# A change to a kernel

A Trainium2 kernel in raw Bass. Each change is traced through the code before it is run; then its result is given, and at the end why.

## The inputs

From the reference program:

~~~python
kernel_name = 'mk_decoder_postln_d2_seqx_r4_89a94b'
~~~

The reference program's inputs, by name, type and shape:

~~~text
x: float32 [8, 256, 512]
ctx_2048: float32 [8, 256, 512]
L0_attn_w_qkv: float32 [1536, 512]
L0_attn_w_out: float32 [512, 512]
L0_xattn_Wq: float32 [512, 512]
L0_xattn_bq: float32 [512]
L0_xattn_Wkv: float32 [512, 1024]
L0_xattn_bkv: float32 [1024]
L0_xattn_Wp: float32 [512, 512]
L0_xattn_bp: float32 [512]
L0_ffn_W0: float32 [2048, 512]
L0_ffn_bias0: float32 [2048]
L0_ffn_W1: float32 [512, 2048]
L0_ffn_bias1: float32 [512]
L1_attn_W_in: float32 [512, 1024]
L1_attn_conv_w: float32 [512, 512, 4]
L1_attn_conv_b: float32 [512]
L1_attn_W_x: float32 [512, 160]
L1_attn_W_dt: float32 [128, 512]
L1_attn_b_dt: float32 [512]
L1_attn_A_log: float32 [512, 16]
L1_attn_D: float32 [512]
L1_attn_W_out: float32 [512, 512]
L1_xattn_Wq: float32 [512, 512]
L1_xattn_Wg: float32 [512, 512]
L1_xattn_bg: float32 [512]
L1_xattn_Wkv: float32 [1024, 512]
L1_xattn_Wo: float32 [512, 512]
L1_ffn_gate: float32 [8, 512]
L1_ffn_expert_bias: float32 [8]
L1_ffn_w1: float32 [8, 256, 512]
L1_ffn_w2: float32 [8, 512, 256]
L1_ffn_w3: float32 [8, 256, 512]
L1_ffn_shared_w1: float32 [256, 512]
L1_ffn_shared_w2: float32 [512, 256]
L1_ffn_shared_w3: float32 [256, 512]
~~~

## The kernel

This version passes the check below. Parts that the changes do not touch are left out, as marked.

~~~python
from contextlib import ExitStack
import concourse.bass as bass
from concourse import mybir
F32 = mybir.dt.float32
F16 = mybir.dt.float16
BF16 = mybir.dt.bfloat16
I16 = mybir.dt.int16
U8 = mybir.dt.uint8
ALU = mybir.AluOpType
ACT = mybir.ActivationFunctionType
AX = mybir.AxisListType
P = 128
B, S, D = 8, 256, 512
T = B * S
TT = T // P
TB = S // P
# ... lines 17 to 24 left out
ONE = 1
class Chain:
    def __init__(self, eng, sem, per=0, turn=0):
        self.eng, self.sem, self.per, self.turn, self.n = eng, sem, per, turn, 0
# ... lines 29 to 64 left out
def flat(a):
    return a.rearrange("p a b -> p (a b)")
# ... lines 67 to 70 left out
def transpose_tokens(pe, dst, src, ident):
    for t in range(TB):
        for c in range(KD):
            ins = pe.transpose(dst[:, c, t * P:(t + 1) * P], src[:, t, c * P:(c + 1) * P], ident[:, :])
# ... lines 75 to 103 left out
def both_stored(stored, count):
    def wait(eng):
        for s in (0, 1):
            eng.wait_ge(stored[s], ONE + 16 * count)
    return wait
class Phase:
    def __init__(self, nc, name, side):
        self.nc, self.name, self.side = nc, name, side
        self.stack, self.scratch, self.sems = ExitStack(), ExitStack(), []
        self.late_vector = self.late_pool = self.late_sync = lambda eng: None
# ... lines 114 to 119 left out
    def sb(self, name, shape, dt=F32):
        return self.stack.enter_context(self.nc.sbuf_tensor(f"{self.name}_{name}", shape, dt, side=self.side))
# ... lines 122 to 125 left out
    def sem(self, name, start=ONE):
        self.sems.append(self.nc.alloc_semaphore(name=f"{self.name}_{name}"))
        if start:
            self.nc.gpsimd.sem_inc(self.sems[-1], start)
        return self.sems[-1]
# ... lines 131 to 136 left out
        for sem in self.sems:
# ... lines 138 to 147 left out
def self_attention(nc, A, x_in, x_out):
    K, V, Y, Q = range(4)
    TURNS = 3 * KD + TB
    with Phase(nc, "sa", "left") as p:
# ... lines 152 to 155 left out
        x_loaded = p.sem("x_loaded"); res_loaded = p.sem("res_loaded"); stored = p.sem("stored")
# ... lines 157 to 160 left out
        oT_ps = p.sem("oT_ps"); oT_sb = p.sem("oT_sb"); y_done = p.sem("y_done")
        chain_s = p.sem("chain_s"); chain_n = p.sem("chain_n"); chain_y = p.sem("chain_y"); v_waited = p.sem("v_waited")
        def finish(eng):
            eng.wait_ge(stored, ONE + 16 * B)
        def shifted(v, n):
# ... lines 166 to 169 left out
            ins.then_inc(chain_y, 1)
            v.wait_ge(chain_y, ONE + n)
            v.tensor_scalar(ln.shifted[:, :], ln.moments[:, :, 1], EPS, None, ALU.add).then_inc(ln.shifted_ready, 1)
            v.wait_ge(ln.rstd_ready, ONE + n)
            v.wait_ge(stored, ONE + 16 * (n - 1))
# ... lines 175 to 177 left out
            ins.then_inc(y_done, 1)
# ... lines 179 to 183 left out
        def late_sync(sp):
            sp.wait_ge(y_done, ONE + B)
            sp.dma_start(tokens(x_out, B - 1), y_out[:, :, :]).then_inc(stored, 16)
        p.finish, p.late_vector, p.late_pool, p.late_sync = finish, late_vector, late_pool, late_sync
        behind, ahead = yield p
        w_qkv = [p.sb(f"w_{name}", [P, KD, D]) for name in "qkv"]
        w_out = p.sb("w_out", [P, KD, D])
        ident = p.sb("ident", [P, P])
# ... lines 192 to 235 left out
        def _(sp):
            sp.dma_start(ident[:, :], A["ident"]).then_inc(consts, 16)
# ... lines 238 to 241 left out
            sp.dma_start(w_out[:, :, :], tiled(A["w_outT"])).then_inc(wo_loaded, 16)
            def step(n, s, post, back, after, later):
                if post:
                    sp.wait_ge(y_done, ONE + n - 1)
# ... lines 246 to 249 left out
                if post and not (isinstance(n, int) and n == B):
                    sp.wait_ge(y_done, ONE + n)
                    sp.dma_start(tokens(x_out, n - 1), y_out[:, :, :]).then_inc(stored, 16)
                if isinstance(n, int) and n == B - 3:
                    ahead.fetch_values(sp)
                if isinstance(n, int) and n == B - 2:
                    ahead.fetch(sp)
                    sp.wait_ge(stored, ONE + 32)
# ... lines 258 to 263 left out
        def _(pe):
            pe.wait_ge(consts, ONE + 16)
            def step(n, s, post, back, after, later):
# ... lines 267 to 277 left out
                def turned(j, i, src):
                    pe.wait_ge(tp_sb, ONE + turn(n, j, i))
                    for r in range(HQ):
                        ins = pe.transpose(tp[:, r, :], src(r), ident[:, :])
# ... lines 282 to 298 left out
                def quarter(use, i, there):
# ... lines 300 to 326 left out
                    else:
                        src, w = (xT[1 - s], w_qkv[2]) if use == V else (oT[1 - s], w_out)
# ... lines 329 to 369 left out
        def _(act):
# ... lines 371 to 380 left out
            def step(n, s, post, back, after, later):
                def keep(use, i):
# ... lines 383 to 388 left out
                    act.activation(out, src, ACT.Copy).then_inc(wide_free[i], 1)
# ... lines 390 to 398 left out
                for j, use in enumerate((K, V, Y, Q)):
# ... lines 400 to 411 left out
                    if back:
# ... lines 413 to 415 left out
                        act.activation(oT[s][:, j, :], oT_psum[:, :], ACT.Copy).then_inc(oT_sb, 1)
            run(act, step)
        @block.vector
        def _(v):
# ... lines 420 to 428 left out
            def maxima(n, s, j):
                v.wait_ge(sc_read, ONE + n * KD + j + 1)
                v.tensor_reduce(top[:, :, 0], masked[j % 2][:, :, 0:P], AX.X, ALU.max)
                v.tensor_reduce(top[:, :, 1], masked[j % 2][:, :, P:], AX.X, ALU.max).then_inc(chain_s, 1)
                v.wait_ge(chain_s, ONE + n * KD + j + 1)
# ... lines 434 to 491 left out
def cross_projections(nc, A, x_in, keep):
    MOVES = 1 + TB * H // 8
    with Phase(nc, "xp", "right") as p:
# ... lines 495 to 516 left out
        def fetch(sp):
            sp.dma_start(keep.ident[:, :], A["ident"]).then_inc(consts, 16)
# ... lines 519 to 521 left out
        def fetch_values(sp):
            sp.dma_start(b_v[:, :], A["L0_xattn_bkv"][D:2 * D].rearrange("(k p) -> p k", p=P),
                         allow_slow_non_contiguous=True).then_inc(b_v_loaded, 16)
# ... lines 525 to 527 left out
        def load_x(sp, n, s):
            sp.dma_start(x[s][:, :, :], tokens(x_in, n)).then_inc(x_loaded[s], 16)
        def load_c(sp, n, s):
            sp.dma_start(cT[s][:, :, :], tiled(A["ctxT"])[:, :, bass.ds(n * S, S)]).then_inc(c_loaded[s], 16)
        def fetch_inputs(sp):
            for s in (0, 1):
                load_x(sp, s, s)
# ... lines 535 to 537 left out
        behind, ahead = yield p
# ... lines 539 to 568 left out
        def _(sp):
            behind.late_sync(sp)
            behind.finish(sp)
            def load(n, s):
# ... lines 573 to 577 left out
                load_x(sp, n, s)
# ... lines 579 to 590 left out
        def _(pe):
            pe.wait_ge(consts, ONE + 48)
            def move(n, s, first, last):
                for u in range(first, last):
# ... lines 595 to 601 left out
                    else:
# ... lines 603 to 605 left out
                        for j in range(8):
                            ins = pe.transpose(flat(bank[:, :, :])[0:3 * HD, j * P:(j + 1) * P],
# ... lines 608 to 615 left out
            def step(n, s, has_move):
# ... lines 617 to 629 left out
                for t in range(TB):
                    for c in range(KD):
                        ins = pe.transpose(as_tiles[:, c, t * P:(t + 1) * P], x[s][:, t, c * P:(c + 1) * P],
                                           keep.ident[:, :])
# ... lines 634 to 666 left out
        def _(act):
            act.wait_ge(consts, ONE + 48)
            act.activation(keep.ident_b[:, :], keep.ident[:, :], ACT.Copy).then_inc(ident_b_ready, 1)
            def move_out(n, s, start, end):
                if start == 0:
                    act.wait_ge(kept, ONE + n * 32)
                for u in range(start, end):
                    act.wait_ge(moved, ONE + n * MOVES + u + 1)
                    bank = vt_ps[(n_banks(s) + u) % 2]
                    if u == 0:
                        ins = act.activation(flat(qT[:, :, :]), flat(bank[:, :, :]), ACT.Copy)
                    else:
                        t, first = (u - 1) // 2, (u - 1) % 2 * 8
                        ins = act.activation(kT[:, first:first + 8, t * P:(t + 1) * P],
                                             flat(bank[:, :, :])[0:3 * HD, :].rearrange("p (h c) -> p h c", c=P), ACT.Copy)
                    ins.then_inc(move_read, 1)
            def step(n, s, has_move):
# ... lines 684 to 688 left out
                act.activation(flat(xT[:, :, :]), flat(wide[0][:, :, :]), ACT.Copy).then_inc(xT_sb, 1)
# ... lines 690 to 693 left out
            for i in range(B):
                act.wait_ge(vt_ready, ONE + i + 1)
                act.activation(ahead.v_int[:, i * TB:(i + 1) * TB, :].rearrange("p t d -> p (t d)"),
                               vt_ps[i % 2][:, :, :].rearrange("p t d -> p (t d)"), ACT.Copy, scale=WHOLE)\
# ... lines 698 to 700 left out
        def _(v):
            behind.late_vector(v)
# ... lines 703 to 757 left out
        def _(g):
            behind.late_pool(g)
# ... lines 760 to 784 left out
def cross_heads(nc, keep):
    with Phase(nc, "xh", "left") as p:
# ... lines 787 to 807 left out
        behind, ahead = yield p
# ... lines 809 to 933 left out
        def _(v):
            def finish(h, s):
                chain = Chain(v, chain_o, 2, h)
                v.wait_ge(exp_done, ONE + (h + 1) * 2 * TT)
                chain(v.tensor_tensor(both[:, :], total[s][:, 0, :], total[s][:, 1, :], ALU.add))
                chain(v.reciprocal(inv[:, :], both[:, :]))
                chain.end()
                v.wait_ge(tile_done, ONE + (h + 1) * TT)
                v.tensor_tensor(ahead.o[:, :, bass.ds(h * HD, HD)], o[:, :, :], each(inv[:, :], HD), ALU.mult)\
                    .then_inc(o_read, 1)
            def body(h, s, first, last):
                for t in range(TT):
# ... lines 946 to 952 left out
                    if t == LAG + 1 and not first:
                        finish(h - 1, (s - 1) % SLOTS)
            heads(v, body)
            finish(H - 1, (H - 1) % SLOTS)
# ... lines 957 to 1003 left out
def cross_output(nc, A, x_in, x_out, keep):
    with Phase(nc, "xo", "right") as p:
# ... lines 1006 to 1013 left out
        stored = [p.sem(f"stored{s}") for s in (0, 1)]
        oT_ps = p.sem("oT_ps"); oT_sb = p.sem("oT_sb"); y_ps = p.sem("y_ps"); y_read = p.sem("y_read")
        xb_ready = p.sem("xb_ready"); y_done = p.sem("y_done"); chain_v = p.sem("chain_v")
        def load_x(sp, n):
            sp.dma_start(x[n % 2][:, :, :], tokens(x_in, n)).then_inc(x_loaded[n % 2], 16)
        def fetch_piece(sp, i):
# ... lines 1020 to 1023 left out
            else:
                load_x(sp, i - KD - 1)
# ... lines 1026 to 1034 left out
        def scaled(v, n, chain):
            s = n % 2
            v.wait_ge(ln.rstd_ready, ONE + n + 1)
            if n >= 2:
                v.wait_ge(stored[s], ONE + 16 * (n // 2))
# ... lines 1040 to 1042 left out
            ins.then_inc(y_done, 1)
# ... lines 1044 to 1051 left out
        def store(sp, n):
            sp.wait_ge(y_done, ONE + n + 1)
            sp.dma_start(tokens(x_out, n), y_out[n % 2][:, :, :]).then_inc(stored[n % 2], 16)
        def late_sync(sp):
            store(sp, B - 1)
        p.fetch_piece, p.pieces, p.o, p.finish = fetch_piece, KD + 3, heads_out, both_stored(stored, B // 2)
        p.late_vector, p.late_pool, p.late_sync = late_vector, late_pool, late_sync
        behind, ahead = yield p
# ... lines 1060 to 1064 left out
        def _(sp):
            ahead.fetch(sp)
            for n in range(B):
                if n >= 1 and n + 1 < B:
                    sp.wait_ge(y_done, ONE + n)
                    load_x(sp, n + 1)
# ... lines 1071 to 1074 left out
                if n == 2:
                    sp.wait_ge(stored[0], ONE + 16)
# ... lines 1077 to 1093 left out
        def _(pe):
            pe.wait_ge(w_loaded, ONE + 16 * (KD + 1))
            def transposes(n):
                if n >= 2:
                    pe.wait_ge(oT_sb, ONE + n - 1)
                for t in range(TB):
                    for c in range(KD):
                        ins = pe.transpose(oT_psum[n % 2][:, c, t * P:(t + 1) * P],
                                           heads_out[:, n * TB + t, c * P:(c + 1) * P], keep.ident[:, :])
                ins.then_inc(oT_ps, 1)
            transposes(0)
            for n in range(B):
# ... lines 1106 to 1108 left out
                if n >= 2:
                    pe.wait_ge(y_read, ONE + n - 1)
                to_tokens(pe, y_psum[n % 2], oT[n % 2], w).then_inc(y_ps, 1)
        @block.scalar
        def _(act):
            def bring(n):
# ... lines 1115 to 1117 left out
                for m in range(KD):
                    ins = act.activation(oT[n % 2][:, m, :], oT_psum[n % 2][:, m, :], ACT.Copy,
# ... lines 1120 to 1129 left out
        def _(v):
            for n in range(B):
# ... lines 1132 to 1136 left out
                v.sem_inc(y_read, 1)
# ... lines 1138 to 1145 left out
def gelu_ffn(nc, A, x_in, x_out):
# ... lines 1147 to 1149 left out
    with Phase(nc, "gf", "left") as p:
# ... lines 1151 to 1156 left out
        ident = p.sb("ident", [P, P])
# ... lines 1158 to 1166 left out
        stored = [p.sem(f"stored{s}") for s in (0, 1)]
        xT_ps = p.sem("xT_ps"); xT_sb = p.sem("xT_sb"); hid_ps = p.sem("hid_ps"); hid_sb = p.sem("hid_sb")
        y_ps = p.sem("y_ps"); y_read = p.sem("y_read"); y_done = p.sem("y_done"); chain_v = p.sem("chain_v")
        chunks = [(w0, A["W0T"], c) for c in range(KD)] + [(w1, A["W1T"], c) for c in range(KD)]
        rests = [rest[:, :], y_out[:, :, :, :].rearrange("p s t d -> p (s t d)")]
        def part(w, c, i):
            return flat(w[i][:, :, :])[:, c * CHUNK:(c + 1) * CHUNK]
        def fetch(sp):
            sp.dma_start(ident[:, :], A["ident"]).then_inc(consts, 16)
            sp.dma_start(b1[:, :], over_partitions(A["L0_ffn_bias1"], D)).then_inc(consts, 16)
            sp.dma_start(b0[:, :], A["L0_ffn_bias0"].rearrange("(k p) -> p k", p=P),
                         allow_slow_non_contiguous=True).then_inc(consts, 16)
# ... lines 1179 to 1189 left out
        def top(act, i):
            w, _, c = chunks[i]
            act.wait_ge(w_loaded[i % 2], ONE + 16 * (i // 2) + 16)
            act.activation(part(w, c, 0), whole[i % 2][:, :], ACT.Copy).then_inc(top_ready, 1)
# ... lines 1194 to 1199 left out
        def middle(act, i):
            w, _, c = chunks[i]
            act.wait_ge(rest_ready, ONE + i + 1)
            act.activation(part(w, c, 1), rests[i % 2], ACT.Copy).then_inc(mid_ready, 1)
# ... lines 1204 to 1209 left out
        p.finish = both_stored(stored, B // 2)
        def normalised(v, chain, n, s):
            return normalise(v, chain, y_out[:, s, :, :], y_out[:, s, :, :], ln, n).then_inc(y_done, 1)
# ... lines 1213 to 1219 left out
        def late_sync(sp):
            sp.wait_ge(y_done, ONE + B)
            sp.dma_start(tokens(x_out, B - 1), y_out[:, 1, :, :]).then_inc(stored[1], 16)
        p.late_vector, p.late_pool, p.late_sync = late_vector, late_pool, late_sync
        behind, ahead = yield p
# ... lines 1225 to 1243 left out
        def _(sp):
            behind.late_sync(sp)
            behind.finish(sp)
# ... lines 1247 to 1250 left out
            def store(pair, s):
                sp.wait_ge(y_done, ONE + pair * 2 + s + 1)
                sp.dma_start(tokens(x_out, pair * 2 + s), y_out[:, s, :, :]).then_inc(stored[s], 16)
            def fetch_ahead():
                ahead.fetch(sp)
                sp.wait_ge(stored[0], ONE + 16)
# ... lines 1257 to 1259 left out
        def _(g):
            behind.late_pool(g)
            inverse_roots(g, ln, B - 1)
        @block.tensor
        def _(pe):
            pe.wait_ge(consts, ONE + 48)
            def turn_input(n, s):
                pe.wait_ge(x_loaded[s], ONE + (n - s) * 8 + 16)
                pe.wait_ge(xT_sb, ONE + n)
                transpose_tokens(pe, as_features(xT_psum), x[s], ident).then_inc(xT_ps, 1)
            def step(n, s, more):
# ... lines 1271 to 1283 left out
                if more:
                    turn_input(n + 1, 1 - s)
                pe.wait_ge(split, ONE + 2 * KD)
                pe.wait_ge(y_read, ONE + n)
# ... lines 1288 to 1298 left out
        def _(act):
            def turned(n):
                act.wait_ge(xT_ps, ONE + n + 1)
                act.wait_ge(hid_ps, ONE + n * HALVES)
                act.activation(flat(xT[:, :, :]), flat(xT_psum[:, :, :]), ACT.Copy).then_inc(xT_sb, 1)
            def step(n, s, more):
# ... lines 1305 to 1312 left out
                if more:
# ... lines 1314 to 1319 left out
        def _(v):
            for i in range(p.inside, len(chunks)):
                remainder(v, i)
            behind.late_vector(v)
            for i in range(p.inside, len(chunks)):
                lowest(v, i)
            def step(pair, s, last):
# ... lines 1327 to 1330 left out
                v.sem_inc(y_read, 1)
                v.wait_ge(stored[s], ONE + pair * 16)
# ... lines 1333 to 1344 left out
def state_space(nc, A, x_in, x_out, hold):
# ... lines 1346 to 1356 left out
    with Phase(nc, "ss", "right") as p:
# ... lines 1358 to 1362 left out
        w_out = p.sb("w_out", [P, KD, D])
        ident = p.sb("ident", [P, P])
# ... lines 1365 to 1372 left out
        x_loaded = p.sem("x_loaded"); res_loaded = p.sem("res_loaded"); stored = p.sem("stored")
# ... lines 1374 to 1378 left out
        y_done = p.sem("y_done"); offset_ready = p.sem("offset_ready"); chain_y = p.sem("chain_y"); waited = p.sem("waited")
        v_waited = p.sem("v_waited")
        ctx_here = [p.sem(f"ctx_here{i}") for i in (0, 1)]; keys_ready = p.sem("keys_ready")
        def fetch(sp):
            sp.dma_start(ident[:, :], A["ident"]).then_inc(consts, 16)
            sp.dma_start(w_in[:, :, :], tiled(A["L1_attn_W_in"])).then_inc(w_loaded, 16)
            for tile, name in ((b_conv, "L1_attn_conv_b"), (b_dt, "L1_attn_b_dt"), (skip, "L1_attn_D")):
                sp.dma_start(tile[:, :], A[name].rearrange("(k p) -> p k", p=P),
                             allow_slow_non_contiguous=True).then_inc(consts, 16)
# ... lines 1388 to 1391 left out
            sp.dma_start(w_out[:, :, :], tiled(A["L1_attn_W_out"])).then_inc(rest_loaded, 16)
        def fetch_inputs(sp):
            sp.dma_start(x[:, :, :], tokens(x_in, 0)).then_inc(x_loaded, 16)
        def finish(eng):
            eng.wait_ge(stored, ONE + 16 * B)
        def seen(v, t):
            v.bn_stats(ln.stats[:, t, :], y[:, t, :]).then_inc(ln.stats_seen, 1)
        def shifted(v, n):
# ... lines 1400 to 1403 left out
            ins.then_inc(chain_y, 1)
            v.wait_ge(chain_y, ONE + n)
            v.tensor_scalar(ln.shifted[:, :], ln.moments[:, :, 1], EPS, None, ALU.add).then_inc(ln.shifted_ready, 1)
        def late_vector(v):
# ... lines 1408 to 1413 left out
            ins.then_inc(y_done, 1)
        def late_pool(g):
            inverse_root(g, ln, B - 1)
        def late_sync(sp):
            sp.wait_ge(y_done, ONE + B)
            sp.dma_start(tokens(x_out, B - 1), y[:, :, :]).then_inc(stored, 16)
        p.fetch, p.fetch_inputs, p.finish = fetch, fetch_inputs, finish
        p.late_vector, p.late_pool, p.late_sync = late_vector, late_pool, late_sync
        behind, ahead = yield p
# ... lines 1423 to 1438 left out
        hold.kv = [flat(a[:, :, :])[:, 0:KD * SUMMED] for a in (delta[0], du[0])]
# ... lines 1440 to 1448 left out
        by_tokens = lambda a: flat(a[:, :, :]).rearrange("p (t d) -> p t d", t=TB)
        early_ctx, early_exp, early_relu = xT, by_tokens(soft), by_tokens(xs[0])
        b_dram = nc.dram_tensor("ss_states", [2, N * S], F32, kind="Internal").ap()
# ... lines 1452 to 1476 left out
        def _(sp):
            behind.late_sync(sp)
            behind.finish(sp)
            def step(q, s, post, back, mid, front):
# ... lines 1481 to 1488 left out
                if post:
                    if not (static and n == 1):
                        sp.wait_ge(stored, ONE + 16 * (n - 1))
# ... lines 1492 to 1495 left out
                if mid:
                    slot = b_dram[(1 - s):(2 - s), :]
# ... lines 1498 to 1500 left out
                    sp.dma_start(slot.rearrange("o (n t) -> (o n) t", t=S), b_rows[:, :]).then_inc(b_out, 16)
# ... lines 1502 to 1504 left out
                    sp.dma_start(flat(b_all[1 - s][:, :, :]), slot.to_broadcast([P, N * S])).then_inc(b_in, 16)
# ... lines 1506 to 1509 left out
                if back:
# ... lines 1511 to 1514 left out
                    sp.dma_start(flat(held[:, :, :]), flat(xs[s][:, :, :])).then_inc(held_in, 16)
# ... lines 1516 to 1518 left out
                if post and not (static and n == B):
                    sp.wait_ge(y_done, ONE + n)
                    sp.dma_start(tokens(x_out, n - 1), y[:, :, :]).then_inc(stored, 16)
            run(sp, step)
        @block.tensor
        def _(pe):
            pe.wait_ge(consts, ONE + 80)
            pe.wait_ge(w_loaded, ONE + 16)
            def step(q, s, post, back, mid, front):
# ... lines 1528 to 1538 left out
                def turn(q, s, k):
                    c = chunk_of(q, s, k)
                    pe.wait_ge(scanned, ONE + c + 1)
                    for t in range(TB):
# ... lines 1543 to 1545 left out
                        for m in range(KD):
                            ins = pe.transpose(turned[r][:, m * P:(m + 1) * P], state[k % RING][:, m, t * P:(t + 1) * P],
                                               ident[:, :])
# ... lines 1549 to 1559 left out
                def blocks(out, src, t):
                    for c in range(KD):
                        ins = pe.transpose(out[:, c * P:(c + 1) * P], src[:, t, c * P:(c + 1) * P], ident[:, :])
                    return ins
                def y_half(t, j):
                    out = fill(j)
                    for c in range(KD):
                        pe.matmul(out[:, :], outT[:, c, t * P:(t + 1) * P], w_out[:, c, :], start=(c == 0), stop=False)
                    for c in range(KD):
                        ins = pe.matmul(out[:, c * P:(c + 1) * P], held[:, c, t * P:(t + 1) * P], ident[:, :],
# ... lines 1570 to 1764 left out
        def _(act):
            act.wait_ge(consts, ONE + 80)
            act.activation(flat(a[:, :, :]), flat(a[:, :, :]), ACT.Exp).then_inc(a_exp, 1)
            def step(q, s, post, back, mid, front):
# ... lines 1769 to 1789 left out
                def copy(out, src, j):
                    act.activation(out, src, ACT.Copy).then_inc(freed[place(s, j)], 1)
# ... lines 1792 to 1806 left out
                for k in range(N):
# ... lines 1808 to 1831 left out
                    if static and n == B - 1:
# ... lines 1833 to 1835 left out
                        elif k == 2:
                            early_features(1, X_T)
                            act.activation(by_blocks(early_val)[:, :, P:], spread(ones[:, :], TB * KD), ACT.Copy)
# ... lines 1839 to 1854 left out
                    if k == 8 and mid:
# ... lines 1856 to 1858 left out
                        act.activation(dt[:, :], src[:, 0:S], ACT.Copy)
                        copy(b_rows[:, :], src[0:N, S:2 * S], DT_B)
                        src = wait_filled(act, q, s, C_T)
                        copy(flat(c_t[1 - s][:, :, :]), src[:, 0:TB * N], C_T)
                    if k == 10 and mid:
# ... lines 1864 to 1873 left out
                        act.activation(flat(soft[:, :, :]), flat(soft[:, :, :]), ACT.Exp, scale=-1.0).then_inc(exp_z, 1)
                        act.wait_ge(exp_z, ONE + n + 2)
                        act.activation(flat(soft[:, :, :]), flat(soft[:, :, :]), ACT.Ln, bias=1.0).then_inc(ln_z, 1)
# ... lines 1877 to 1887 left out
                    if k == 13 and post and not (static and n == B):
# ... lines 1889 to 1892 left out
                        ins.then_inc(y_done, 1)
# ... lines 1894 to 1899 left out
        def _(g):
            behind.late_pool(g)
# ... lines 1902 to 1904 left out
            for m in range(KD):
                ins = g.tensor_scalar(diag[:, m, :], ident[:, :], skip[:, m:m + 1], None, ALU.mult)
            ins.then_inc(diag_ready, 1)
            def step(q, s, post, back, mid, front):
# ... lines 1909 to 1921 left out
                for k in range(N):
                    if k == 2 and post:
# ... lines 1924 to 1929 left out
                        g.tensor_tensor(flat(acc[1 - s][:, :, :]), flat(acc[1 - s][:, :, :]), flat(gate[1 - s][:, :, :]),
# ... lines 1931 to 1946 left out
        def _(v):
            behind.late_vector(v)
# ... lines 1949 to 1954 left out
            v.tensor_scalar(flat(a[:, :, :]), flat(a[:, :, :]), -1.0, None, ALU.mult).then_inc(a_ready, 1)
            def step(q, s, post, back, mid, front):
                n = q * 2 + s
                static = isinstance(q, int)
                def scan(k):
# ... lines 1960 to 1962 left out
                    v.tensor_tensor_scan(flat(state[k % RING][:, :, :]), flat(decay[k % RING][:, :, :]),
                                         flat(state[k % RING][:, :, :]), 0.0, ALU.mult, ALU.add).then_inc(scanned, 1)
# ... lines 1965 to 1974 left out
                for k in range(N):
# ... lines 1976 to 1994 left out
                    if k == 12 and mid:
                        v.wait_ge(ln_z, ONE + n + 2)
                        later = delta[1 - s]
                        v.tensor_tensor(flat(later[:, :, :]), flat(later[:, :, :]), flat(soft[:, :, :]), ALU.add)\
                            .then_inc(delta_ready, 1)
                        v.wait_ge(delta_ready, ONE + n + 2)
                        v.tensor_tensor(flat(du[1 - s][:, :, :]), flat(later[:, :, :]), flat(u[:, :, :]), ALU.mult)\
                            .then_inc(du_ready, 1)
            run(v, step)
def linear_attention(nc, A, x_in, x_out, hold):
    SMALL = 1e-6
    with Phase(nc, "la", "left") as p:
        ln = Norm(p)
        ident = p.sb("ident", [P, P])
# ... lines 2009 to 2013 left out
        stored = [p.sem(f"stored{s}") for s in (0, 1)]
# ... lines 2015 to 2019 left out
        oT_ps = p.sem("oT_ps"); oT_sb = p.sem("oT_sb"); y_ps = p.sem("y_ps"); y_read = p.sem("y_read"); y_done = p.sem("y_done")
        chain_v = p.sem("chain_v"); chain_y = p.sem("chain_y")
        old = flat(hold.w_conv[:, :, :, :].rearrange("p t k n -> p (t k) n"))
        w_kv = old[:, 0:2 * KD * D].rearrange("p (k n) -> p k n", k=KD)
        w_q = old[:, 2 * KD * D:3 * KD * D].rearrange("p (k n) -> p k n", k=KD)
        w_g = old[:, 3 * KD * D:4 * KD * D].rearrange("p (k n) -> p k n", k=KD)
        old = flat(hold.w_in[:, :, :])
        w_o = old[:, 0:KD * D].rearrange("p (k n) -> p k n", k=KD)
        x = [old[:, KD * D:KD * D + TB * D].rearrange("p (t d) -> p t d", t=TB)]
        cT = [old[:, KD * D + TB * D:KD * D + 2 * TB * D].rearrange("p (k s) -> p k s", k=KD)]
        b_g = hold.w_dt
        def load_c(sp, n, s):
            sp.dma_start(cT[s][:, :, :], tiled(A["ctxT"])[:, :, bass.ds(n * S, S)]).then_inc(c_loaded[s], 16)
        def load_x(sp, n, s):
            sp.dma_start(x[s][:, :, :], tokens(x_in, n)).then_inc(x_loaded[s], 16)
        def fetch(sp):
            sp.dma_start(ident[:, :], A["ident"]).then_inc(consts, 16)
            sp.dma_start(mask[:, 0:P], A["blocks"]).then_inc(consts, 16)
            sp.dma_start(mask[:, P:], A["block_sums"]).then_inc(consts, 16)
            sp.dma_start(b_g[:, :], over_partitions(A["L1_xattn_bg"], D)).then_inc(consts, 16)
            for tile, name in ((w_q, "wqT"), (w_g, "wgT"), (w_o, "woT")):
                sp.dma_start(tile, tiled(A[name])).then_inc(w_loaded, 16)
        def fetch_keys(sp):
            sp.dma_start(w_kv, tiled(A["wkvT"])).then_inc(kv_loaded, 16)
        def fetch_inputs(sp):
            load_x(sp, 0, 0)
        def late_vector(v):
            last = Chain(v, chain_y, 3, B - 1)
# ... lines 2048 to 2053 stand in the diff
            sp.wait_ge(y_done, ONE + B)
            sp.dma_start(tokens(x_out, B - 1), y_out[1][:, :, :]).then_inc(stored[1], 16)
        p.fetch, p.fetch_inputs, p.finish = fetch, fetch_inputs, both_stored(stored, B // 2)
        p.late_vector, p.late_pool, p.late_sync = late_vector, late_pool, late_sync
        p.fetch_keys, p.w_kv, p.kv_loaded = fetch_keys, w_kv, kv_loaded
        behind, ahead = yield p
        x.append(p.sb("x1", [P, TB, D]))
        cT.append(p.sb("cT1", [P, KD, S]))
        y_out = [p.sb(f"y_out{s}", [P, TB, D]) for s in (0, 1)]
        xT = p.sb("xT", [P, KD, S])
        low = p.sb("low", [P, TB * D])
        k = p.sb("k", [P, TB, D])
        val = p.sb("val", [P, TB * KD, SUMMED])
        q = p.sb("q", [P, KD, S])
        g = p.sb("g", [P, TB, D])
        kv = p.sb("kv", [P, KD, SUMMED])
        z = p.sb("z", [P, TB * H])
        o = p.sb("o", [P, TB, D])
        oT = p.sb("oT", [P, KD, S])
        y = p.sb("y", [P, TB, D])
        w = [p.ps(f"w{i}", [P, TB, D]) for i in range(3)]
        kv_psum = p.ps("kv_psum", [P, KD - 1, SUMMED])
        last_psum = p.ps("last_psum", [P, 1 + TB, SUMMED])
        block = p.block()
        def steps(eng, step):
            for n in range(EARLY):
                step(n, n % 2, n > 0, True, False)
            with eng.Fori(0, (B - EARLY) // 2) as pair:
                for s in (0, 1):
                    step(pair * 2 + EARLY + s, s, True, True, True)
            step(B, 0, True, False, False)
        @block.sync
        def _(sp):
            behind.late_sync(sp)
            behind.finish(sp)
            def load(n):
                if n < B:
                    if n >= 2:
                        sp.wait_ge(x_free[n % 2], ONE + n // 2)
                    load_x(sp, n, n % 2)
            def load_keys(n):
                if n < B:
                    if n >= EARLY + 2:
                        sp.wait_ge(v_ps, ONE + n - 1 - EARLY)
                    load_c(sp, n, n % 2)
            load(1)
            load_keys(EARLY)
            load_keys(EARLY + 1)
            for n in range(B - 1):
                load(n + 2)
                if n >= EARLY:
# ... lines 2105 to 2111 stand in the diff
        @block.gpsimd
        def _(gp):
            behind.late_pool(gp)
            behind.finish(gp)
            ahead.fetch_experts(gp)
            inverse_roots(gp, ln, B - 1)
        @block.tensor
        def _(pe):
            pe.wait_ge(consts, ONE + 64)
            pe.wait_ge(ones_set, ONE + 1)
            def step(n, s, has_y, back, keys):
                if keys:
                    pe.wait_ge(c_loaded[s], ONE + (n - EARLY - s) * 8 + 16)
                    pe.wait_ge(q_sb, ONE + n)
                    to_tokens(pe, w[0], cT[s], w_kv).then_inc(k_ps, 1)
                    pe.wait_ge(g_raw, ONE + n)
                    to_tokens(pe, w[1], cT[s], w_kv, at=D).then_inc(v_ps, 1)
                if isinstance(n, int) and n == 0:
                    pe.wait_ge(w_loaded, ONE + 48)
                if has_y:
                    pe.wait_ge(o_sb, ONE + n)
                    transpose_tokens(pe, as_features(w[2]), o, ident).then_inc(oT_ps, 1)
                if back:
                    pe.wait_ge(x_loaded[s], ONE + (n - s) * 8 + 16)
                    pe.wait_ge(q_sb, ONE + n)
                    if keys:
                        pe.wait_ge(k_sb, ONE + n - EARLY + 1)
                    transpose_tokens(pe, as_features(w[0]), x[s], ident).then_inc(xT_ps, 1)
# ... lines 2140 to 2156 left out
                if back:
                    pe.wait_ge(q_sb, ONE + n + 1)
                    pe.wait_ge(kv_sb, ONE + n + 1)
                    if has_y:
                        pe.wait_ge(y_read, ONE + n)
# ... lines 2162 to 2168 left out
        def _(act):
            def step(n, s, has_y, back, keys):
                if keys:
# ... lines 2172 to 2174 left out
                    act.activation(val[:, :, 0:P], flat(w[1][:, :, :]).rearrange("p (k d) -> p k d", d=P),
                                   ACT.Copy).then_inc(v_sb, 1)
                if has_y:
                    act.wait_ge(oT_ps, ONE + n)
                    act.activation(flat(oT[:, :, :]), flat(w[2][:, :, :]), ACT.Copy).then_inc(oT_sb, 1)
                if back:
                    act.wait_ge(xT_ps, ONE + n + 1)
                    act.activation(flat(xT[:, :, :]), flat(w[0][:, :, :]), ACT.Copy).then_inc(xT_sb, 1)
# ... lines 2183 to 2185 left out
                    act.activation(flat(g[:, :, :]), flat(g[:, :, :]), ACT.Tanh, scale=0.5).then_inc(g_sb, 1)
# ... lines 2187 to 2189 left out
        def _(v):
            v.memset(val[:, :, P:], 1.0).then_inc(ones_set, 1)
            behind.late_vector(v)
            v.wait_ge(consts, ONE + 64)
            def step(n, s, has_y, back, keys):
                chain = Chain(v, chain_v, 3, n)
                def feature_map(turn, at, ps_ready, src, dst, ready):
                    v.wait_ge(ps_ready, ONE + at + 1)
                    v.tensor_scalar(low[:, :], flat(src[:, :, :]), 0.0, None, ALU.min).then_inc(low_ready, 1)
                    v.wait_ge(low_exp, ONE + turn + 1)
                    v.scalar_tensor_tensor(flat(dst[:, :, :]), flat(src[:, :, :]), 0.0, low[:, :],
# ... lines 2201 to 2204 left out
                if has_y:
                    last = Chain(v, chain_y, 3, n - 1)
                    v.wait_ge(y_ps, ONE + n)
                    last(v.tensor_tensor(y[:, :, :], w[2][:, :, :], x[1 - s][:, :, :], ALU.add))
                    v.sem_inc(y_read, 1)
                    v.sem_inc(x_free[1 - s], 1)
                    v.wait_ge(stored[1 - s], ONE + (n - 1 - (1 - s)) * 8)
                    if back:
                        normalise(v, last, y, y_out[1 - s], ln, n - 1).then_inc(y_done, 1)
                        last.end()
                if back:
# ... lines 2216 to 2242 left out
                    v.scalar_tensor_tensor(flat(o[:, :, :]), flat(g[:, :, :]), 1.0, flat(o[:, :, :]),
                                           ALU.add, ALU.mult).then_inc(o_sb, 1)
                    chain.end()
            steps(v, step)
def experts(nc, A, x_in, x_out):
    E = 8
    HID = 256
    KH = HID // P
    RING = 4
    with Phase(nc, "ex", "right") as p:
        ln = Norm(p)
        w1 = p.sb("w1", [P, E * KD, HID], BF16)
        w3 = p.sb("w3", [P, E * KD, HID], BF16)
        w2 = p.sb("w2", [P, E * KH, D], BF16)
        s1 = p.sb("s1", [P, KD, HID])
        s3 = p.sb("s3", [P, KD, HID])
        s2 = p.sb("s2", [P, KH, D])
        router = p.sb("router", [P, KD, E])
        bias = p.sb("bias", [P, E])
        order = p.sb("order", [P, E])
        ident = p.sb("ident", [P, P])
        x = [p.sb(f"x{s}", [P, TB, D]) for s in (0, 1)]
        consts = p.sem("consts"); s_loaded = p.sem("s_loaded"); e_loaded = p.sem("e_loaded", start=0)
        x_loaded = [p.sem(f"x_loaded{s}") for s in (0, 1)]
        res_loaded = p.sem("res_loaded")
        stored = [p.sem(f"stored{s}") for s in (0, 1)]
        xT_ps = p.sem("xT_ps"); xT_sb = p.sem("xT_sb"); r_ps = p.sem("r_ps"); r_exp = p.sem("r_exp")
# ... lines 2270 to 2276 stand in the diff
            for tile, name in ((w1, "w1T"), (w3, "w3T"), (w2, "w2T")):
                g.dma_start(tile[:, :, :], tiled(A[name])).then_inc(e_loaded, 16)
        def fetch(sp):
            sp.dma_start(ident[:, :], A["ident"]).then_inc(consts, 16)
            sp.dma_start(order[:, :], A["order"]).then_inc(consts, 16)
            sp.dma_start(bias[:, :], over_partitions(A["L1_ffn_expert_bias"], E)).then_inc(consts, 16)
            sp.dma_start(router[:, :, :], tiled(A["routerT"])).then_inc(consts, 16)
# ... lines 2284 to 2290 stand in the diff
        xT = [p.sb(f"xT{s}", [P, KD, S]) for s in (0, 1)]
        score = p.sb("score", [P, TB, E])
        left = p.sb("left", [P, TB, E])
        same = p.sb("same", [P, TB, E])
        best = p.sb("best", [P, TB])
# ... lines 2296 to 2301 stand in the diff
        act1 = [p.sb(f"act1_{i}", [P, KH, S], BF16) for i in (0, 1)]
        hid = [p.sb(f"hid{i}", [P, KH, S], BF16) for i in (0, 1)]
        shared1 = p.sb("shared1", [P, KH, S])
        shared = p.sb("shared", [P, KH, S])
        y = p.sb("y", [P, TB, D])
        y_psum = p.ps("y_psum", [P, TB, D])
        up1 = [p.ps(f"up1_{i}", [P, KH, S]) for i in (0, 1)]
        up3 = [p.ps(f"up3_{i}", [P, KH, S]) for i in (0, 1)]
        xin = [p.ps(f"xin{i}", [P, D]) for i in range(TB)]
        w_dram = nc.dram_tensor("ex_weights", [2, E * S], F32, kind="Internal").ap()
        block = p.block()
        UPS = E + 1
        def steps(eng, step):
            with eng.Fori(0, B // 2 - 1) as pair:
                step(pair * 2, 0, True)
                step(pair * 2 + 1, 1, True)
            step(B - 2, 0, True)
# ... lines 2319 to 2335 stand in the diff
                for i in (0, 1):
                    half = E // 2 * S
                    sp.dma_start(flat(everywhere[n % 2][:, i * E // 2:(i + 1) * E // 2, :]),
                                 slot[:, i * half:(i + 1) * half].to_broadcast([P, half])).then_inc(w_here[i], 16)
            def load_res(n):
# ... lines 2341 to 2357 stand in the diff
                sp.wait_ge(stored[s], ONE + 16 * (B // 2))
        @block.gpsimd
        def _(g):
            behind.late_pool(g)
            inverse_roots(g, ln)
            g.wait_ge(e_loaded, 48)
        @block.tensor
        def _(pe):
            pe.wait_ge(consts, ONE + 64)
# ... lines 2367 to 2372 stand in the diff
                ins.then_inc(xT_ps, 1)
            def route(n, s):
                pe.wait_ge(xT_sb, ONE + n + 1)
                for t in range(TB):
                    for c in range(KD):
# ... lines 2378 to 2383 stand in the diff
                to_features(pe, up3[0], s3, 0, xT[s], KH).then_inc(up_ps, 1)
                def expand(e):
                    pe.wait_ge(xe_ready, ONE + n * E + e + 1)
                    if e == 0:
                        if isinstance(n, int) or s == 0:
                            pe.wait_ge(e_loaded, 48)
                    else:
                        pe.wait_ge(hid_ready, ONE + n * UPS + e)
                    j = (e + 1) % 2
                    to_features(pe, up1[j], w1[:, e * KD:(e + 1) * KD, :], 0, xeT[e % RING], KH)
                    to_features(pe, up3[j], w3[:, e * KD:(e + 1) * KD, :], 0, xeT[e % RING], KH).then_inc(up_ps, 1)
                def contract(e):
                    pe.wait_ge(hid_ready, ONE + n * UPS + e + 2)
                    if e < 0:
                        pe.wait_ge(y_read, ONE + n)
                    for t in range(TB):
                        for k in range(KH):
                            lhs, rhs = (shared, s2[:, k, :]) if e < 0 else (hid[e % 2], w2[:, e * KH + k, :])
                            ins = pe.matmul(y_psum[:, t, :], lhs[:, k, t * P:(t + 1) * P], rhs,
                                            start=(e < 0 and k == 0), stop=(e == E - 1 and k == KH - 1))
                    ins.then_inc(down, 1)
                if more:
                    turn_input(n + 1, 1 - s)
                for e in range(E):
                    expand(e)
# ... lines 2409 to 2417 stand in the diff
        def _(act):
            act.wait_ge(consts, ONE + 64)
            def front(n, s):
                act.wait_ge(xT_ps, ONE + n + 1)
                for t, bank in enumerate(xin):
                    ins = act.activation(xT[s][:, :, t * P:(t + 1) * P], bank[:, :].rearrange("p (a c) -> p a c", c=P),
                                         ACT.Copy)
                ins.then_inc(xT_sb, 1)
# ... lines 2426 to 2431 stand in the diff
                act.activation(flat(shared1[:, :, :]), flat(up1[0][:, :, :]), ACT.Silu).then_inc(act_ready, 1)
                if more:
                    front(n + 1, 1 - s)
                for e in range(E):
                    act.wait_ge(up_ps, ONE + n * UPS + e + 2)
                    if e >= 2:
                        act.wait_ge(hid_ready, ONE + n * UPS + e)
                    act.activation(flat(act1[e % 2][:, :, :]), flat(up1[(e + 1) % 2][:, :, :]), ACT.Silu)\
# ... lines 2440 to 2447 stand in the diff
            v.wait_ge(consts, ONE + 64)
            def choose(n):
                chain = Chain(v, chain_r, 3 + 6, n)
                v.wait_ge(r_exp, ONE + n + 1)
                chain(v.tensor_scalar(score[:, :, :], score[:, :, :], 1.0, None, ALU.add))
                chain(v.reciprocal(score[:, :, :], score[:, :, :]))
                chain(v.tensor_tensor(left[:, :, :], score[:, :, :], spread(bias[:, :], TB), ALU.add))
                best_of(chain, pick)
                chain(v.scalar_tensor_tensor(flat(left[:, :, :]), flat(pick[:, :, :]), NEG, flat(left[:, :, :]),
                                             ALU.mult, ALU.add))
                chain.end()
            def best_of(chain, dst):
                chain(v.tensor_reduce(best[:, :], left[:, :, :], AX.X, ALU.max))
                chain(v.tensor_tensor(same[:, :, :], left[:, :, :], each(best[:, :], E), ALU.is_equal))
                chain(v.tensor_tensor(same[:, :, :], same[:, :, :], spread(order[:, :], TB), ALU.mult))
                chain(v.tensor_reduce(best[:, :], same[:, :, :], AX.X, ALU.max))
                chain(v.tensor_tensor(dst[:, :, :], same[:, :, :], each(best[:, :], E), ALU.is_equal))
            def choose_second(n):
# ... lines 2466 to 2472 stand in the diff
                half = E // 2
                if e % half == 0:
                    v.wait_ge(w_here[e // half], ONE + 16 * (n + 1))
                v.tensor_tensor(xeT[e % RING][:, :, :], xT[s][:, :, :], spread(everywhere[s][:, e, :], KD), ALU.mult)\
                    .then_inc(xe_ready, 1)
            def step(n, s, more):
                chain = Chain(v, chain_y, 3, n)
                v.wait_ge(act_ready, ONE + n * UPS + 1)
                v.wait_ge(down, ONE + n * UPS)
                v.tensor_tensor(shared[:, :, :], up3[0][:, :, :], shared1[:, :, :], ALU.mult).then_inc(hid_ready, 1)
                for e in range(E):
                    if e + 2 < E:
                        scaled(n, s, e + 2)
                    v.wait_ge(act_ready, ONE + n * UPS + e + 2)
                    v.wait_ge(down, ONE + n * UPS + e - 1) if e >= 2 else v.wait_ge(down, ONE + n * UPS)
                    v.tensor_tensor(hid[e % 2][:, :, :], up3[(e + 1) % 2][:, :, :], act1[e % 2][:, :, :],
                                    ALU.mult).then_inc(hid_ready, 1)
                    if more and e == 1:
                        choose(n + 1)
                    if more and e == 2:
                        choose_second(n + 1)
                if more:
                    v.wait_ge(xT_sb, ONE + n + 2)
                    scaled(n + 1, 1 - s, 0)
                    scaled(n + 1, 1 - s, 1)
# ... lines 2498 to 2500 left out
                v.sem_inc(y_read, 1)
                v.wait_ge(stored[s], ONE + (n - s) * 8)
                normalise(v, chain, y, y_out[s], ln, n).then_inc(y_done, 1)
# ... lines 2504 to 2506 left out
            behind.late_vector(v)
# ... lines 2508 to 2511 left out
def decoder(nc, A, out):
    keep, hold = Phase(nc, "xa", "right"), Phase(nc, "hold", "right")
    keep.ident = keep.sb("ident", [P, P])
# ... lines 2515 to 2519 left out
    after = [nc.dram_tensor(f"x_after_{name}", [T, D], F32, kind="Internal").ap()
             for name in ("self_attention", "cross_attention", "gelu_ffn", "state_space", "linear_attention")]
# ... lines 2522 to 2542 left out
def layouts(i):
# ... lines 2544 to 2548 left out
    return {
# ... lines 2550 to 2567 left out
        "ident": np.eye(P, dtype=np.float32),
# ... lines 2569 to 2582 left out
~~~

## The check

Each version is built for the chip and then run in the instruction-level simulator with its race detector on. The run must end, and the outputs must be finite and agree with the reference within bounds. A version can fail by a data race, a semaphore race, a deadlock, NaN or inf, wrong values, a read of memory that it has not written, or a refusal by the build. The simulator fills memory that was never written with NaN and refuses most reads of bytes that still belong to an earlier tile.

## Change 1, to the kernel above

~~~diff
--- before.py
+++ after.py
@@ -2048,6 +2048,7 @@
             last.n = 1
             normalise(v, last, y, y_out[1], ln, B - 1).then_inc(y_done, 1)
             last.end()
+            v.wait_ge(y_done, ONE + B)
         def late_pool(g):
             inverse_root(g, ln, B - 1)
         def late_sync(sp):
@@ -2105,7 +2106,8 @@
                     load_keys(n + 2)
                 if n == B - 2:
                     ahead.fetch(sp)
-                    sp.wait_ge(stored[0], ONE + 16)
+                    for s in (0, 1):
+                        sp.wait_ge(stored[s], ONE + 16)
                     ahead.fetch_inputs(sp)
                 sp.wait_ge(y_done, ONE + n + 1)
                 sp.dma_start(tokens(x_out, n), y_out[n % 2][:, :, :]).then_inc(stored[n % 2], 16)
@@ -2270,7 +2272,7 @@
         xe_ready = p.sem("xe_ready"); chosen = p.sem("chosen"); w_out = p.sem("w_out")
         w_here = [p.sem(f"w_here{i}") for i in (0, 1)]
         up_ps = p.sem("up_ps"); act_ready = p.sem("act_ready"); hid_ready = p.sem("hid_ready"); down = p.sem("down")
-        y_read = p.sem("y_read"); y_done = p.sem("y_done"); chain_r = p.sem("chain_r"); chain_s = p.sem("chain_s"); chain_y = p.sem("chain_y")
+        wT_ps = p.sem("wT_ps"); wT_sb = p.sem("wT_sb"); y_read = p.sem("y_read"); y_done = p.sem("y_done"); chain_r = p.sem("chain_r"); chain_s = p.sem("chain_s"); chain_y = p.sem("chain_y")
         def load_x(sp, n, s):
             sp.dma_start(x[s][:, :, :], tokens(x_in, n)).then_inc(x_loaded[s], 16)
         def fetch_experts(g):
@@ -2284,7 +2286,8 @@
             for tile, name in ((s1, "s1T"), (s3, "s3T"), (s2, "s2T")):
                 sp.dma_start(tile[:, :, :], tiled(A[name])).then_inc(s_loaded, 16)
         def fetch_inputs(sp):
-            load_x(sp, 0, 0)
+            for s in (0, 1):
+                load_x(sp, s, s)
         p.fetch, p.fetch_inputs, p.fetch_experts = fetch, fetch_inputs, fetch_experts
         behind, ahead = yield p
         y_out = [p.sb(f"y_out{s}", [P, TB, D]) for s in (0, 1)]
@@ -2296,6 +2299,7 @@
         pick = p.sb("pick", [P, TB, E])
         picked = p.sb("picked", [P, TB, E])
         weight = p.sb("weight", [P, TB, E])
+        wT = p.sb("wT", [TB * E, P])
         everywhere = [p.sb(f"everywhere{s}", [P, E, S]) for s in (0, 1)]
         res = p.sb("res", [P, TB, D])
         xeT = [p.sb(f"xeT{i}", [P, KD, S], BF16) for i in range(RING)]
@@ -2319,17 +2323,15 @@
             step(B - 1, 1, False)
         @block.sync
         def _(sp):
-            behind.late_sync(sp)
-            behind.finish(sp)
             def weights(n):
                 slot = w_dram[n % 2:n % 2 + 1, :]
-                sp.wait_ge(chosen, ONE + n + 1)
+                sp.wait_ge(wT_sb, ONE + n + 1)
                 if n >= 1:
                     for i in (0, 1):
                         sp.wait_ge(w_here[i], ONE + 16 * n)
-                by_token = slot.rearrange("o (e t p) -> (o p) t e", e=E, t=TB)
+                by_expert = slot.rearrange("o (e t p) -> (o e) t p", e=E, t=TB)
                 for t in range(TB):
-                    sp.dma_start(by_token[:, t, :], weight[:, t, :], allow_slow_non_contiguous=True).then_inc(w_out, 16)
+                    sp.dma_start(by_expert[:, t, :], wT[t * E:(t + 1) * E, :]).then_inc(w_out, 16)
                 sp.wait_ge(w_out, ONE + 32 * (n + 1))
                 if n >= 2:
                     sp.wait_ge(xe_ready, ONE + (n - 1) * E)
@@ -2341,17 +2343,16 @@
                 if n >= 1:
                     sp.wait_ge(y_read, ONE + n)
                 sp.dma_start(res[:, :, :], tokens(x_in, n)).then_inc(res_loaded, 16)
-            load_x(sp, 1, 1)
             weights(0)
-            load_res(0)
+            behind.late_sync(sp)
+            behind.finish(sp)
             for n in range(B):
-                if n + 1 < B:
-                    weights(n + 1)
-                if n > 0:
-                    load_res(n)
                 if n + 2 < B:
                     sp.wait_ge(xT_ps, ONE + n + 1)
                     load_x(sp, n + 2, n % 2)
+                load_res(n)
+                if n + 1 < B:
+                    weights(n + 1)
                 sp.wait_ge(y_done, ONE + n + 1)
                 sp.dma_start(tokens(x_out, n), y_out[n % 2][:, :, :]).then_inc(stored[n % 2], 16)
             for s in (0, 1):
@@ -2367,6 +2368,7 @@
             def turn_input(n, s):
                 pe.wait_ge(x_loaded[s], ONE + (n - s) * 8 + 16)
                 pe.wait_ge(r_exp, ONE + n)
+                pe.wait_ge(wT_sb, ONE + n)
                 for t, bank in enumerate(xin):
                     for c in range(KD):
                         ins = pe.transpose(bank[:, c * P:(c + 1) * P], x[s][:, t, c * P:(c + 1) * P], ident[:, :])
@@ -2378,6 +2380,9 @@
                         ins = pe.matmul(xin[0][:, t * E:(t + 1) * E], xT[s][:, c, t * P:(t + 1) * P], router[:, c, :],
                                         start=(c == 0), stop=(c == KD - 1))
                 ins.then_inc(r_ps, 1)
+            def turn_weights(n):
+                pe.wait_ge(chosen, ONE + n + 1)
+                pe.transpose(xin[1][0:TB * E, 0:P], flat(weight[:, :, :]), ident[:, :]).then_inc(wT_ps, 1)
             def step(n, s, more):
                 pe.wait_ge(hid_ready, ONE + n * UPS)
                 to_features(pe, up1[0], s1, 0, xT[s], KH)
@@ -2409,9 +2414,12 @@
                     if e == 0 and more:
                         route(n + 1, 1 - s)
                     contract(e - 1)
+                    if e == 4 and more:
+                        turn_weights(n + 1)
                 contract(E - 1)
             turn_input(0, 0)
             route(0, 0)
+            turn_weights(0)
             pe.wait_ge(s_loaded, ONE + 48)
             steps(pe, step)
         @block.scalar
@@ -2426,6 +2434,10 @@
             def odds(n):
                 act.wait_ge(r_ps, ONE + n + 1)
                 act.activation(flat(score[:, :, :]), xin[0][:, 0:TB * E], ACT.Exp, scale=-1.0).then_inc(r_exp, 1)
+            def copy_weights(n):
+                act.wait_ge(wT_ps, ONE + n + 1)
+                act.wait_ge(w_out, ONE + 32 * n)
+                act.activation(wT[:, :], xin[1][0:TB * E, 0:P], ACT.Copy).then_inc(wT_sb, 1)
             def step(n, s, more):
                 act.wait_ge(up_ps, ONE + n * UPS + 1)
                 act.wait_ge(hid_ready, ONE + n * UPS)
@@ -2440,8 +2452,11 @@
                         .then_inc(act_ready, 1)
                     if e == 0 and more:
                         odds(n + 1)
+                    if e == 4 and more:
+                        copy_weights(n + 1)
             front(0, 0)
             odds(0)
+            copy_weights(0)
             steps(act, step)
         @block.vector
         def _(v):
@@ -2466,7 +2481,7 @@
                 chain = Chain(v, chain_s, 6, n)
                 best_of(chain, picked)
                 chain(v.tensor_tensor(pick[:, :, :], pick[:, :, :], picked[:, :, :], ALU.add))
-                v.wait_ge(w_out, ONE + 32 * n)
+                v.wait_ge(wT_ps, ONE + n)
                 v.tensor_tensor(weight[:, :, :], pick[:, :, :], score[:, :, :], ALU.mult).then_inc(chosen, 1)
                 chain.end()
             def scaled(n, s, e):
~~~

### Trace

1. The hunks, in order.
 - la `late_vector`: gains `v.wait_ge(y_done, ONE + B)`.
 - la sync, n == B-2: waits both `stored[0]` and `stored[1]` at ONE+16 before `ahead.fetch_inputs`.
 - ex semaphores: `wT_ps` and `wT_sb` are added.
 - ex `fetch_inputs`: loads x[0] and x[1].
 - ex tiles: `wT` [16, 128] fp32, 512 bytes per partition.
 - ex sync: `weights` waits `wT_sb` and stores rows of `wT`; `weights(0)` moves ahead of `late_sync` and `finish`; `load_x(1)` leaves; the loop becomes load_x, load_res, weights, store.
 - ex PE: `turn_input` waits `wT_sb`; `turn_weights` writes `xin[1][0:16, 0:128]`.
 - ex ScalarE: `copy_weights` reads that bank into `wT`.
 - ex VectorE: `choose_second` waits `wT_ps` where it waited `w_out`.

2. `late_vector`. Can y_done reach ONE+B = 9? The steps with `has_y` and `back` are n = 1..7, giving 7 increments; `late_vector`'s own normalise gives the eighth; the start value gives 1. The total is 9, and the waiting increment is issued before the wait. The normalise depends on gpsimd's `late_pool`, which ex's gpsimd runs first. It closes.

3. la sync at n = 6. Stores 0 to 5 were issued in trips 0 to 5. `stored[1]` carries batches 1, 3 and 5. Could 17 be reached by a mixture of DMAs? The Trainium skill (DMA page) warns that two DMAs in flight on one semaphore can fill a count early. The vector's `v.wait_ge(stored[1 - s], ONE + (n - 1 - (1 - s)) * 8)` at n = 4, s = 0 waits stored[1] >= 1+2*8 = 17 before batch 3 is normalised, so store 3 is issued only after store 1 has fully landed. For slot 0, step n = 3 waits stored[0] >= 17 before batch 2. The value 17 therefore means batches 0 and 1 are in DRAM when x[0] and x[1] are read.

4. x[1] early. Its tile is made in the same list as x[0], before `yield p`, so it is on hand when la fetches. In ex, `x_loaded[1]` reaches 17, and `turn_input(1, 1)` waits ONE+0+16 = 17. `load_x(n + 2)` refills a slot after `xT_ps` >= ONE+n+1, when the PE has read it; n = 0 refills slot 0 after transpose 0, n = 5 brings batch 7. These loads stand after `behind.finish(sp)`, so all la stores have landed. `load_res` also stands after it.

5. Does `weights(0)` ahead of `late_sync` hang? It needs wT_sb >= 2: ScalarE `copy_weights(0)` needs wT_ps >= 2 and w_out >= 1; the PE `turn_weights(0)` needs chosen >= 2; the vector's choice follows r_exp and `late_vector`. `late_vector` needs y_done, the gpsimd root and no ex sync work; batch 7's `stored[1]` wait is 1+(7-1)*8 = 49, met by stores 1, 3 and 5, which la's sync issued. The vector prelude at 2508–2511 is left out; the printed parts require nothing from `late_sync`. x[0] and consts were fetched during la. No cycle appears.

6. Could the broadcast into `everywhere[0]` now strike la's live bytes, with `finish` coming later? ex is on the "right" and la's y_out on the "left", and la's phase is still live because `late_sync` reads it. Readers of the shared `hold` tiles precede the last normalise through y_ps; the new wait for y_done in `late_vector` is on the path to `chosen`, then wT_ps, wT_sb and the DMA. Covered.

7. Layout. `flat(weight)` is [128, (t e)]; the transpose gives row t*8+e, column p: out [16, 128] from in [128, 16] with a 128x128 identity, fp32 in and out, within one 2 KiB bank. `wT[t*E:(t+1)*E, :]` is [8, 128]; `by_expert[:, t, :]` is [8, 128] at address e*256+t*128+p, the same place `by_token` used. DMA reads SBUF, not PSUM, as required, and ScalarE may read PSUM at partition 0. Values agree.

8. Bank xin[1]. Writers: `turn_input` and `turn_weights`; readers: `front` and `copy_weights`. Can PE and ScalarE meet there? The PSUM page of the Trainium skill makes a bank and quadrant the unit of collision. `route(n+1)` waits xT_sb >= ONE+n+2 earlier in PE order, so `front(n+1)` has read the bank before `turn_weights(n+1)`. The next `turn_input(n+2)` waits wT_sb >= ONE+n+2, met by copy n+1. For n+2 = 1: wT_sb >= 2. No overlap is left, and nothing accumulates in xin[1].

9. Reuse of `weight` and `wT`. `choose_second(n)` waits wT_ps >= ONE+n, so transposes 0..n-1 have read `weight`; no DMA reads it any more. `copy_weights(n)` waits w_out >= ONE+32n, so both DMAs of each earlier batch have finished with `wT`. Increments for batch n cannot help, since those DMAs wait for that copy. The DRAM slot waits for w_here >= ONE+16n as before, and `everywhere` waits for xe_ready >= ONE+(n-1)*8.

10. Middle trip, step n = 3, for deadlock. ScalarE at e = 4 issues its activation, then waits wT_ps >= 6. The PE reaches `turn_weights(4)` after contract(3), which needs hid_ready >= 1+27+5 = 33: shared plus e = 0..3. The vector's hid for e = 3 needs act_ready of e = 3, issued before ScalarE stops, and down >= 1+27+2 or less, given by contract(-1) and contract(0). `choose(4)` at e = 1 needs r_exp from `odds` at e = 0; `choose_second(4)` needs wT_ps >= 5, already there. The chain is acyclic.

11. Sync over the same trip. Iteration 3: xT_ps >= 5, load_x(5), load_res(3) after y_read >= 4, weights(4) after wT_sb >= 6, store 3. y_read of batch 2 comes at the end of vector step 2, whose `scaled(3, ...)` needs weights(3) from iteration 2. That was issued before iteration 2's wait on y_done, and res for batch 2 was loaded there too. Iteration 7 skips weights(8), and step(7) with `more` false makes no ninth transpose.

12. Names and space. `wT_ps` and `wT_sb` start at ONE through `p.sem`; `wT` is written by ScalarE before any DMA reads it. Growth is 512 bytes per partition and two semaphores; the totals cannot be formed from the printed lines.

13. No fault was found. The riskiest new access is the broadcast DMA issued before la's `finish`, closed by the wait `v.wait_ge(y_done, ONE + B)` on the path to `chosen`; next is bank xin[1], closed by `pe.wait_ge(wT_sb, ONE + n)`. The forecast is a pass, with some doubt left for the unseen allocation and vector prelude.

Verdict before the run: it passes the check (chance of passing: 88 in 100).

### Result

The version passed the check.

## Why change 1 passed

A near version failed with a data race:

~~~text
RaceCondition: Single-core race (core 0)
WRITE(ex_xeT0) without proper synchronization with prior op READ(la_y) which is DVE instruction #2200, but this WRITE is only synchronized with DVE instructions through #2199.
Prior Instruction I-30314 : DVE TensorScalarPtr wait:S[la_rstd_ready]>=9 out=[dt.float32@la_y_out1_set:[[1024, 128], [1, 512]]] in=[dt.float32@la_y_set:[[1024, 128], [1, 512]], dt.float32@la_moments_set:[[4, 128], [1, 1]], dt.float32@la_rstd_set:[[2, 128], [1, 1]]] op0=AluOpType.subtract reverse0=False op1=AluOpType.mult reverse1=False apply_transpose=False is_tensor_scalar_addr=False is_scalar_tensor_tensor=False is_tensor_tensor_scan=False negate_second_output=False 
[cut]
~~~

From that version to this one:

~~~diff
--- before.py
+++ after.py
@@ -2049,4 +2049,5 @@
             normalise(v, last, y, y_out[1], ln, B - 1).then_inc(y_done, 1)
             last.end()
+            v.wait_ge(y_done, ONE + B)
         def late_pool(g):
             inverse_root(g, ln, B - 1)
~~~

The version holds because the wait added at the end of la's `late_vector`, `v.wait_ge(y_done, ONE + B)`, replaces an order that another part of the change took away.

Earlier, ex's sync queue ran `behind.late_sync(sp)`, which waits `y_done` at ONE + B, before `weights(0)`. The vector engine's wait on `w_here` before it writes `xeT` therefore carried la's last normalise with it. Now `weights(0)` comes first, its printed chain is `chosen`, `wT_ps`, `wT_sb`, and `w_here` no longer implies that `y_done` was reached.

The near version lacks only the added line. Its message names WRITE(ex_xeT0) against READ(la_y) by DVE #2200, whose output is la_y_out1: the last normalise of la. The write is ordered only through #2199. `ex_xeT0` thus shares bytes with `la_y`; the writer is likely `v.tensor_tensor(xeT[e % RING]...` in `scaled`, on the same engine. If so, the detector asks for a semaphore order even between two DVE instructions; the part of the message shown does not print the writer. The `y_done` increment that the added line waits for is on the final normalise instruction, so all later vector work is ordered after the read.

What the missing line would do on a chip is not run.

The trace in hindsight. Step 2 decided it: `y_done` reaches 1 + 7 + 1 = 9, so the added wait can be met, and it orders all vector work that follows `late_vector`.

The right line was named but for the wrong access. Step 6 is false where it treats la as separate memory, "la's phase is still live", with only the "shared `hold` tiles" overlapping: the message pairs `ex_xeT0` with `la_y`. Step 13 is false in "the riskiest new access is the broadcast DMA": the write in the message is to `ex_xeT0`, an old write whose order the move of `weights(0)` removed. Steps 5, 6 and 13 are also false in putting `late_vector`, and with it the new wait, ahead of `chosen`: a `chosen` increment by a DVE instruction after #2200 would have reached the write through `w_here`, yet the message orders the write only through #2199. Batch 0's choice must therefore stand before `late_vector` in the left-out lines, and the added wait does not order the broadcast DMA.

The allocation and the left-out vector prelude were rested on unseen lines; the pass settles the prelude for the simulator only. The other counts recheck.

To carry over. When a DMA routine moves ahead of the waits that closed the previous phase, check each later wait on that DMA for orders it used to carry, including between two instructions of one engine whose tiles share bytes.
